# A change to a kernel

A Trainium2 kernel in raw Bass. Each change is traced through the code before it is run; then its result is given, and at the end why.

## The inputs

From the reference program:

~~~python
kernel_name = 'mk_vit_tower_cls_d1_tok_img512_r4_7e84dc'
~~~

The reference program's inputs, by name, type and shape:

~~~text
x: float32 [16, 96, 96, 3]
cls_tok: float32 [1, 1, 128]
L0_tok_conv_w: float32 [16, 16, 15, 128]
L0_tok_conv_b: float32 [128]
L0_tok_gamma: float32 [128]
L0_tok_beta: float32 [128]
L0_tok_dense_w: float32 [128, 128]
L0_tok_dense_b: float32 [128]
L0_attn_Wqkv: float32 [384, 128]
L0_attn_gamma: float32 [384]
L0_attn_beta: float32 [384]
L0_attn_Wproj: float32 [128, 128]
L0_attn_bproj: float32 [128]
L0_ffn_router_w: float32 [128, 8]
L0_ffn_w1: float32 [8, 128, 512]
L0_ffn_b1: float32 [8, 512]
L0_ffn_w2: float32 [8, 512, 128]
L0_ffn_b2: float32 [8, 128]
L0_ffn_gamma: float32 [8, 128]
L0_ffn_beta: float32 [8, 128]
~~~

## The kernel

This version passes the check below. Parts that the changes do not touch are left out, as marked.

~~~python
from contextlib import ExitStack
import numpy as np
import concourse.bass as bass
from concourse import mybir
F32 = mybir.dt.float32
BF16 = mybir.dt.bfloat16
F32R = mybir.dt.float32r
ALU = mybir.AluOpType
ACT = mybir.ActivationFunctionType
AX = mybir.AxisListType
B, IMG, CH, PATCH, D = 16, 96, 3, 16, 128
SIDE = IMG // PATCH
NP = SIDE * SIDE
NT = NP + 1
TOK = B * NT
PTOK = B * NP
TILES = -(-TOK // 128)
PAD = TILES * 128
HEADS, HD = 8, 16
E, F = 8, 512
FT = F // 128
BANK = 512
HALVES = (slice(0, TOK // 2), slice(TOK // 2, TOK))
ORDER = (0, 1, 2, 6, 7, 3, 4, 5)
PCUTS = ((0, BANK), (BANK, PTOK))
XROW = (IMG + 2) * CH
K_FIRST = (B // 2 - 1) * NT + 64
RNE = float(2 ** 23)
TIE = float(2 ** -22)
CAP = 4.0
V_B1, V_B2, V_CONVB, V_TG, V_TB, V_DENSEB, V_AG, V_AB, V_BPROJ, V_CLS, NV = 0, 32, 40, 41, 42, 43, 44, 47, 50, 51, 52
C_ID, C_CENTRE, C_NOT_LAST, C_NOT_FIRST, C_EVEN, C_ODD, C_RANK, C_TOP, C_BOTTOM, C_EPS, C_KEEP, C_TIE, CN = \
    0, 128, 256, 257, 258, 259, 260, 268, 269, 270, 273, 275, 276
EPS = (1e-3, 1e-5, 1e-6)
# ... lines 35 to 51 left out
class Steps:
    def __init__(self, eng, sem):
        self.eng, self.sem, self.n = eng, sem, 0
    def mark(self, ins):
        self.n += 1
        ins.then_inc(self.sem, 1)
    def wait(self):
        self.eng.wait_ge(self.sem, self.n)
    def then(self, ins):
        self.mark(ins)
        self.wait()
def vit_layer(nc, consts, x, cls_tok, conv_w, conv_b, tok_g, tok_b, dense_w, dense_b, wqkv, attn_g, attn_b,
              wproj, bproj, router_w, w1, b1, w2, b2, ffn_g, ffn_b, out):
    with ExitStack() as ctx:
        def sb(name, shape, dt=F32):
            return ctx.enter_context(nc.sbuf_tensor(name, shape, dt))
        def sem(name):
            return ctx.enter_context(nc.semaphore(name))
        cst = sb("cst", [128, CN])
# ... lines 71 to 77 left out
        vecT = sb("vecT", [128, NV])
# ... lines 79 to 94 left out
        H = sb("H", [128, B, NT])
# ... lines 96 to 101 left out
        bnst = sb("bnst", [128, 3, 2, 6])
        bnmv = sb("bnmv", [128, 3, 2])
        bn_s = sb("bn_s", [128, 8, 3])
        bn_scale = sb("bn_scale", [128, 3])
        bn_shift = sb("bn_shift", [128, 3])
# ... lines 107 to 109 left out
        A = sb("A", [128, 4, B // 2, 2 * NT], BF16)
# ... lines 111 to 114 left out
        L = sb("L", [128, TILES, E])
# ... lines 116 to 130 left out
        with ExitStack() as scope:
            def room(name, shape, dt=F32):
                return scope.enter_context(nc.sbuf_tensor(name, shape, dt))
# ... lines 134 to 136 left out
            XT = room("XT", [128, 8, PTOK])
# ... lines 138 to 149 left out
        with ExitStack() as scope:
            pre = scope.enter_context(nc.sbuf_tensor("pre", [128, 3, TOK], F32))
            pre2 = scope.enter_context(nc.sbuf_tensor("pre2", [128, 3, TOK], F32))
            spk = scope.enter_context(nc.sbuf_tensor("spk", [128, TOK], F32))
            spk2 = scope.enter_context(nc.sbuf_tensor("spk2", [128, TOK], F32))
            av0 = scope.enter_context(nc.sbuf_tensor("av0", [128, 4, 4, NT], F32))
# ... lines 156 to 158 left out
        PS = ctx.enter_context(nc.psum_tensor("PS", [128, 8, BANK], F32))
        def wide(bank, cols):
            return PS[:, bank:bank + 2, :].rearrange("p b n -> p (b n)")[:, 0:cols]
        def halves(bank):
            return PS[:, bank:bank + 2, 0:TOK // 2]
        def in_halves(row):
            return row.rearrange("p (h n) -> p h n", h=2)
        def tile5(bank, t, rows=128):
            return PS[0:rows, bank + t // 4, (t % 4) * 128:(t % 4) * 128 + 128]
        s_cst, s_x, s_vec = sem("s_cst"), [sem("s_x0"), sem("s_x1")], sem("s_vec")
# ... lines 169 to 190 left out
        qkv_ps, bn_var, bn_root, bn_ok, pre_ok, spike_ok = (sem(n) for n in
                                                            ("qkv_ps", "bn_var", "bn_root", "bn_ok", "pre_ok", "spike_ok"))
# ... lines 193 to 202 left out
        dve_own, pool_own, act_own = sem("dve_own"), sem("pool_own"), sem("act_own")
        def gather(copy, k):
            m, c = k // 3, k % 3
            pix = xin[:, 1 + 8 * m:9 + 8 * m, CH:CH + IMG * CH].rearrange("p r (j w c) -> p j r w c", w=PATCH, c=CH)
            return copy(own_px[:, k, :, :].rearrange("p j (r w) -> p j r w", w=PATCH), pix[:, :, :, :, c])
        block = ctx.enter_context(nc.Block())
        @block.sync
        def _(sp):
            bands = x.rearrange("b (i r) w c -> (b i) r (w c)", r=PATCH)
            wq = conv_w.rearrange("i j c d -> (i j) (c d)")
            for m in range(2):
                nc.sync.dma_start(xin[:, 1 + 8 * m:9 + 8 * m, CH:CH + IMG * CH],
                                  bands[:, 8 * m:8 * m + 8, :]).then_inc(s_x[m], 16)
                if m == 0:
                    nc.sync.dma_start(cst[:, :], consts).then_inc(s_cst, 16)
                else:
                    sides = (conv_w[:, 0, 3:6, :], conv_w[:, PATCH - 1, 6:9, :], conv_w[0, :, 9:12, :],
# ... lines 220 to 224 left out
                for s, step in ((0, 0), (1, 1), (2, -1), (3, PATCH), (4, -PATCH)):
                    lo, hi = max(0, 128 * m + step), min(256, 128 * m + 128 + step)
                    nc.sync.dma_start(wsh[lo - step - 128 * m:hi - step - 128 * m, s, m, :],
                                      wq[lo:hi, 3 * s * D:(3 * s + 3) * D]).then_inc(s_w[m][s], 16)
                if m == 0:
                    sp.wait_ge(pads, 2)
# ... lines 231 to 249 left out
            def fill_first(e, slot):
                src = parts[:, e, 0:2, :] if isinstance(e, int) else parts[:, bass.ds(e, 1), 0:2, :].rearrange("p o k f -> p (o k) f")
                nc.sync.dma_start(slot_w[:, slot, 0:2, :].bitcast(F32), src.bitcast(F32)).then_inc(w1_slot[slot], 16)
                nc.sync.dma_start(b1s[:, slot, :], vecT[:, bass.ds(e * FT + V_B1, FT)]).then_inc(b1_slot[slot], 16)
            def fill_second(e, slot):
                src = parts[:, e, 2:4, :] if isinstance(e, int) else parts[:, bass.ds(e, 1), 2:4, :].rearrange("p o k f -> p (o k) f")
                nc.sync.dma_start(slot_w[:, slot, 2:4, :].bitcast(F32), src.bitcast(F32)).then_inc(w2_slot[slot], 16)
            def load(e):
                sp.wait_ge(w2_cen, e + 1)
                nc.sync.dma_start(raw[:, 1, e, :].rearrange("p (f d) -> p f d", d=D),
                                  w2[e + E // 2].rearrange("(f p) d -> p f d", p=128)).then_inc(s_w2[e + E // 2], 16)
                sp.wait_ge(w1_low, e + 1)
                nc.sync.dma_start(raw[:, 0, e, :], w1[e + E // 2]).then_inc(s_w1[e + E // 2], 16)
# ... lines 263 to 292 left out
        def _(pool):
# ... lines 294 to 302 left out
            for side, row, mask in ((2, 0, C_TOP), (3, PATCH + 1, C_BOTTOM)):
                for c in range(CH):
                    nc.gpsimd.tensor_scalar(
                        halo[:, :, c, side, :],
                        xw[:, row, 1:IMG + 1, c].rearrange("p (j w) -> p j w", w=PATCH),
                        cst[0:96, mask:mask + 1], None, ALU.mult).then_inc(halo_ok, 1)
            pool.wait_ge(s_x[0], 16)
            pool.wait_ge(s_x[1], 16)
# ... lines 311 to 317 left out
            pool.wait_ge(tails, 8)
            nc.gpsimd.tensor_scalar(H[:, :, 0], sq[:, 0:B], 0.0, vecT[:, V_CLS:V_CLS + 1], ALU.mult, ALU.add).then_inc(h_ok, 1)
            nc.gpsimd.tensor_scalar(Hc[:, :, 0], sq[:, 0:B], 0.0, vecC[:, V_CLS:V_CLS + 1], ALU.mult, ALU.add).then_inc(h_ok, 1)
            def remainder(part):
                pool.wait_ge(wpart_ok, part + 1)
                left = wrem[:, part - 1, :, :] if part else wtT[:, :, :]
                nc.gpsimd.tensor_tensor(wrem[:, part, :, :], left, wpart[:, part, :, :], ALU.subtract).then_inc(wrem_ok, 1)
            for e in range(E):
                at = e % (E // 2)
# ... lines 327 to 330 left out
                nc.gpsimd.tensor_tensor(cen[:, e % 2, :].rearrange("p (f d) -> p f d", d=D),
                                        raw[:, 1, at, :].rearrange("p (f d) -> p f d", d=D),
                                        w2m[:, e, :].unsqueeze(2).to_broadcast([128, FT, D]), ALU.subtract).then_inc(w2_cen, 1)
                if e < 2:
                    remainder(e)
                pool.wait_ge(s_w1[e], 16)
                pool.wait_ge(w1_high, e + 1)
                nc.gpsimd.tensor_tensor(parts[:, e, 1, :], raw[:, 0, at, :], parts[:, e, 0, :].bitcast(F32),
                                        ALU.subtract).then_inc(w1_low, 1)
                pool.wait_ge(w2_high, e + 1)
                nc.gpsimd.tensor_tensor(parts[:, e, 3, :], cen[:, e % 2, :], parts[:, e, 2, :].bitcast(F32),
                                        ALU.subtract).then_inc(w2_low, 1)
            def low(e, f, begin=False):
                pool.wait_ge(hi_ok, e * FT + (f + 1))
                if not begin:
                    pool.wait_ge(mm2_done, e * FT + (f + 1 - FT))
                nc.gpsimd.tensor_tensor(hs[:, 1, f, :], rel[:, f, :], hs[:, 0, f, :].bitcast(F32),
                                        ALU.subtract).then_inc(lo_pool, 1)
            def gamma(e):
                pool.wait_ge(z_ok, e + 2)
                pool.wait_ge(acc_ok, e + 1)
                row = gbc[:, e:e + 1, :] if isinstance(e, int) else gbc[:, bass.ds(e, 1), :]
                nc.gpsimd.tensor_tensor(zg[:, :, :], z[:, :, :], row.to_broadcast([128, TILES, D]), ALU.mult).then_inc(zg_ok, 1)
            def add(e):
                pool.wait_ge(zg_ok, e + 2)
                nc.gpsimd.tensor_tensor(acc[:, :, :], acc[:, :, :], zg[:, :, :], ALU.add).then_inc(acc_ok, 1)
# ... lines 357 to 376 left out
        def _(pe):
            pe.wait_ge(s_cst, 16)
            def stay_awake(n, bank):
                for _ in range(n):
                    nc.tensor.matmul(PS[:, bank, BANK - 128:BANK], ident, ident, start=True, stop=True)
# ... lines 382 to 394 left out
            def turn_own(k):
                pe.wait_ge(px_dve if k % 3 == 2 else px_act, 1 + k // 3 if k % 3 == 2 else 2 * (k // 3) + k % 3 + 1)
                turn(k)
            for k in range(3):
                turn_own(k)
            stay_awake(3, 5)
            for at, k in enumerate(ORDER):
# ... lines 402 to 417 left out
                if at == 7:
                    pe.wait_ge(small_sb, 2)
                    nc.tensor.matmul(PS[:, 4, 128:128 + NV], centre, vecT[:, :], start=True, stop=True).then_inc(small_ps, 1)
                pe.wait_ge(wk_ok, at + 1)
                pe.wait_ge(xt_sb, k + 1)
# ... lines 423 to 428 left out
            pe.wait_ge(small_sb, 3)
            nc.tensor.matmul(PS[:, 4, 200:201], dw[:, :], vecT[:, V_TB:V_TB + 1], start=True, stop=True).then_inc(small_ps, 1)
            def squares(n, bank):
                for t in range(TILES):
                    if t in (0, 2):
                        pe.wait_ge(sq_ok, 2 * n - 1 + t // 2)
                    mm = nc.tensor.matmul(PS[:, bank, t:t + 1], sq[:, 128 * t:128 * t + 128], ones[:, :], start=True, stop=True)
                mm.then_inc(var_ps, 1)
            def spread(n, bank):
                for t in range(TILES):
                    if t < 3:
                        pe.wait_ge(diag_ok, 3 * (n - 1) + t + 1)
                    else:
                        pe.wait_ge(diag_act, (TILES - 3) * (n - 1) + t - 2)
                    mm = nc.tensor.matmul(tile5(bank, t), twos[:, :], diag[:, t, :], start=True, stop=True)
                mm.then_inc(bc_ps, 1)
            stay_awake(3, 1)
# ... lines 446 to 448 left out
            for v in (1, 0):
                for n, (a, b) in enumerate(PCUTS):
                    mm = nc.tensor.matmul(PS[:, 2 * v + n, 0:b - a], dwg[:, v, :], ysb[:, a:b], start=True, stop=True)
                mm.then_inc(t_ps, 1)
                if v == 1:
                    pe.wait_ge(small_sb, 4)
                    nc.tensor.matmul(PS[:, 4, 202:203], centre, c0[:, 0:1], start=True, stop=True).then_inc(small_ps, 1)
            pe.wait_ge(small_sb, 5)
            stay_awake(3, 7)
            spread(1, 4)
            stay_awake(9, 7)
            squares(2, 6)
            stay_awake(6, 7)
            spread(2, 4)
            stay_awake(8, 7)
            pe.wait_ge(wpart_ok, 3)
            for which, bank in ((1, 0), (0, 2), (2, 6)):
                for n in range(2):
                    pe.wait_ge(xs_ok, n + 1)
                    for part in range(3):
                        mm = nc.tensor.matmul(PS[:, bank + n, 0:TOK // 2], wpart[:, part, which, :], xs[:, HALVES[n]],
                                              start=(part == 0), stop=(part == 2))
                    mm.then_inc(qkv_ps, 1)
            def scores(rnd, banks):
                for p in range(4):
                    pr = 4 * rnd + p
                    for half in range(2):
                        col = NT * (2 * pr + half)
                        for hp in range(4):
                            mm = nc.tensor.matmul(
                                PS[64 * half:64 * half + 64, banks[hp], 2 * NT * p:2 * NT * p + 2 * NT],
                                kvs[32 * hp:32 * hp + 32, 0, col:col + 64], qe[32 * hp:32 * hp + 32, :, col:col + NT],
                                start=True, stop=True)
                mm.then_inc(sc_ps, 1)
            stay_awake(26, 4)
            pe.wait_ge(spike_ok, 3)
            pe.wait_ge(pre_ok, 2)
            scores(0, (0, 1, 2, 3))
            pe.wait_ge(spike_ok, 5)
            for pr in range(B // 2):
                for half in range(2):
                    col = NT * (2 * pr + half)
                    mm = nc.tensor.transpose(PS[64 * half:64 * half + 64, 5, 64 * pr:64 * pr + 64].bitcast(BF16),
                                             kvs[:, 1, col:col + 64], identb[:, :])
            mm.then_inc(vt_ps, 1)
            stay_awake(5, 4)
            pe.wait_ge(vt_sb, 1)
            pe.wait_ge(pre_ok, 3)
            pe.wait_ge(spike_ok, 7)
            scores(1, (4, 5, 6, 7))
            for rnd in range(2):
                pe.wait_ge(sc_sb, 2)
                stay_awake(2, 3)
                for p in range(4):
                    pr = 4 * rnd + p
                    if rnd:
                        pe.wait_ge(sc_sb, 3 + p // 2)
                    for half in range(2):
                        rows = slice(64 * half, 64 * half + NT)
                        for hp in range(4):
                            mm = nc.tensor.matmul(
                                PS[32 * hp:32 * hp + 32, 2 * rnd + half, 2 * NT * p:2 * NT * p + 2 * NT],
                                vtok[rows, pr, 32 * hp:32 * hp + 32], A[rows, hp, pr, :], start=True, stop=True)
                mm.then_inc(av_ps, 1)
            stay_awake(8, 4)
            for which, bank in ((4, 6), (3, 4)):
                for n in range(2):
                    pe.wait_ge(os_ok, n + 1)
                    for part in range(3):
                        mm = nc.tensor.matmul(PS[:, bank + n, 0:TOK // 2], wpart[:, part, which, :],
                                              os_[:, HALVES[n]], start=(part == 0), stop=(part == 2))
                    mm.then_inc(proj_ps, 1)
            stay_awake(2, 1)
            squares(3, 0)
            stay_awake(6, 1)
            spread(3, 2)
            pe.wait_ge(h2_ok, 3)
            for t in range(TILES):
                n = min(128, TOK - 128 * t)
                mm = nc.tensor.transpose(tile5(6, t, n), H[:, :, :].rearrange("p b n -> p (b n)")[:, 128 * t:128 * t + n], ident)
            mm.then_inc(h2t_ps, 1)
            def exact(bank, w, x, start, stop, closed=None, begin=False):
                for n in range(2):
                    if closed is not None:
                        pe.wait_ge(ysum_ok, closed * 2 + (n - 1))
                    for k, (i, j) in enumerate(((0, 0), (1, 0), (0, 1))):
                        if begin and k != 1:
                            pe.wait_ge(x3_low if k else x3_high, n + 1)
                        mm = nc.tensor.matmul(PS[:, bank + n, 0:TOK // 2], w[i], x[j][:, n * TOK // 2:(n + 1) * TOK // 2],
                                              start=start and k == 0, stop=stop and k == 2)
                return mm
            def first(slot, f, begin=False):
                exact(2 * (f % 2), [slot_w[:, slot, k, 128 * f:128 * f + 128] for k in (0, 1)],
                      [X3p[:, k, :] for k in (0, 1)], True, True, begin=begin).then_inc(g_ps, 1)
            def second(slot, f, closed):
                exact(4, [slot_w[:, slot, k, 128 * f:128 * f + 128] for k in (2, 3)],
                      [hs[:, k, f, :] for k in (0, 1)], f == 0, f == FT - 1, closed).then_inc(mm2_done, 1)
            def turn_back(bank=6):
                for t in range(TILES):
                    mm = nc.tensor.transpose(tile5(bank, t), ysum[:, 128 * t:128 * t + 128], ident)
                mm.then_inc(turn_ps, 1)
            def window(pair, slot, begin=False, end=False):
# ... lines 551 to 607 left out
        def _(act):
            def own_pixels(m):
                act.wait_ge(s_x[m], 16)
                for c in (0, 1):
                    gather(nc.scalar.copy, 3 * m + c).then_inc(px_act, 1)
            def evacuate(k):
                rows = 128 if k < 7 else 64
                act.wait_ge(xt_ps, k + 1)
                at = 2 * (k % 2)
                nc.scalar.copy(
                    XT[0:rows, k, :].rearrange("p (q b j) -> p b j q", j=3, b=2),
                    PS[0:rows, at:at + 2, 0:288].rearrange("p b (j q) -> p b j q", j=3)).then_inc(xt_sb, 1)
            act.wait_ge(tails, 1)
            nc.scalar.activation(junk[:, 0, 0:1], ones[:, :], ACT.Sqrt).then_inc(act_own, 1)
            own_pixels(0)
            evacuate(0)
# ... lines 624 to 632 left out
            act.wait_ge(small_ps, 2)
            nc.scalar.copy(vecT[:, :], PS[:, 4, 0:NV]).then_inc(small_sb, 1)
            act.wait_ge(small_ps, 3)
            nc.scalar.copy(vecC[:, :], PS[:, 4, 128:128 + NV]).then_inc(small_sb, 1)
            def bf16_part(part):
                if part:
                    act.wait_ge(wrem_ok, part)
                src = wrem[:, part - 1, :, :] if part else wtT[:, :, :]
                nc.scalar.copy(wpart[:, part, :, :], src).then_inc(wpart_ok, 1)
            def means(e):
                act.wait_ge(s_w2[e], 16)
                for f in range(FT):
                    m = nc.scalar.activation(junk[:, f, :], raw[:, 1, e % (E // 2), 128 * f:128 * f + 128], ACT.Identity,
                                             scale=1.0 / D, accum_out=w2m[:, e, f:f + 1])
                m.then_inc(w2m_ok, 1)
            def high_first(e):
                act.wait_ge(s_w1[e], 16)
                nc.scalar.copy(parts[:, e, 0, :], raw[:, 0, e % (E // 2), :]).then_inc(w1_high, 1)
            def high_second(e):
                act.wait_ge(w2_cen, e + 1)
                nc.scalar.copy(parts[:, e, 2, :], cen[:, e % 2, :]).then_inc(w2_high, 1)
# ... lines 654 to 657 left out
            for half in range(2):
                cols = slice(half * PTOK // 2, (half + 1) * PTOK // 2)
                nc.scalar.activation(sq[:, cols], wide(6, PTOK)[:, cols], ACT.Square,
                                     bias=vecC[:, V_CONVB:V_CONVB + 1]).then_inc(sq_ok, 1)
            nc.scalar.activation(ysb[:, :], wide(6, PTOK), ACT.Identity, bias=vecC[:, V_CONVB:V_CONVB + 1]).then_inc(y_ok, 1)
            act.wait_ge(wcen_ok, 1)
            bf16_part(0)
            act.wait_ge(small_ps, 4)
            nc.scalar.activation(c0[:, 0:1], PS[:, 4, 200:201], ACT.Identity,
                                 bias=vecT[:, V_DENSEB:V_DENSEB + 1]).then_inc(small_sb, 1)
            def root(n):
                act.wait_ge(v_ok, n)
                nc.scalar.activation(r_s[:, :], r_v[:, :], ACT.Sqrt).then_inc(root_ok, 1)
            def last_diagonals(n):
                act.wait_ge(r_ok, n)
                for t in range(3, TILES):
                    nc.scalar.activation(diag[:, t, :], ident, ACT.Copy, scale=r_h[:, t:t + 1]).then_inc(diag_act, 1)
            root(1)
            act.wait_ge(t_ps, 1)
            nc.scalar.copy(h0[:, 1, :], wide(2, PTOK)).then_inc(t_sb, 1)
            act.wait_ge(small_ps, 5)
            nc.scalar.copy(c0[:, 1:2], PS[:, 4, 202:203]).then_inc(small_sb, 1)
            last_diagonals(1)
            tokens = sq[:, 0:TOK].rearrange("p (b n) -> p b n", b=B)
            nc.scalar.activation(tokens[:, :, 0], Hc[:, :, 0], ACT.Square)
            act.wait_ge(t_ps, 2)
            nc.scalar.copy(h0[:, 0, :], wide(0, PTOK)).then_inc(t_sb, 1)
            high_first(0)
            high_second(0)
            high_first(1)
            bf16_part(1)
            act.wait_ge(small_sb, 5)
            h1b = h1[:, :].rearrange("p (b n) -> p b n", b=B)
            for half in range(2):
                act.wait_ge(h0_ok, half + 1)
                b = slice(half * B // 2, (half + 1) * B // 2)
                nc.scalar.activation(tokens[:, b, 1:NT], h1b[:, b, :], ACT.Square, bias=c0[:, 1:2]).then_inc(sq_ok, 1)
            nc.scalar.activation(Hc[:, :, 1:NT], h1b, ACT.Identity, bias=c0[:, 1:2]).then_inc(h_ok, 1)
            root(2)
            high_second(1)
            act.wait_ge(h0_ok, 3)
            nc.scalar.activation(H[:, :, 1:NT], ysb[:, :].rearrange("p (b n) -> p b n", b=B), ACT.Identity,
                                 bias=c0[:, 0:1]).then_inc(h_ok, 1)
            last_diagonals(2)
            bf16_part(2)
            high_first(2)
            means(4)
            high_second(2)
            high_first(3)
            high_first(4)
            act.wait_ge(bn_var, 1)
            nc.scalar.activation(bn_s[:, 0, :], bnmv[:, :, 1], ACT.Sqrt, bias=cst[:, C_EPS + 1:C_EPS + 2]).then_inc(bn_root, 1)
            high_second(3)
            act.wait_ge(bn_ok, 1)
            for which, bank in ((1, 0), (0, 2), (2, 6)):
                nc.scalar.activation(in_halves(pre[:, which, :]), halves(bank), ACT.Relu, scale=bn_scale[:, which:which + 1],
                                     bias=bn_shift[:, which:which + 1]).then_inc(pre_ok, 1)
            high_second(4)
            means(5)
            high_first(5)
            act.wait_ge(vt_ps, 1)
            nc.scalar.copy(vtok[:, :, :].rearrange("p r d -> p (r d)"), PS[:, 5, :].bitcast(BF16)).then_inc(vt_sb, 1)
            high_second(5)
            means(6)
            high_first(6)
            for rnd in range(2):
                act.wait_ge(av_ps, rnd + 1)
                o = PS[:, 2 * rnd, 0:8 * NT].rearrange("p (r e n) -> p r e n", e=2, n=NT)
                nc.scalar.activation(av0[:, 2 * rnd, :, :], o[:, :, 0, :], ACT.Identity, scale=evens[:, 0:1],
                                     bias=cst[:, C_TIE:C_TIE + 1]).then_inc(av_even, 1)
            high_second(6)
            means(7)
            high_first(7)
            for half in range(2):
                act.wait_ge(h2_ok, half + 1)
                cols = slice(half * TOK // 2, (half + 1) * TOK // 2)
                nc.scalar.activation(sq[:, cols], Hc[:, :, :].rearrange("p b n -> p (b n)")[:, cols],
                                     ACT.Square).then_inc(sq_ok, 1)
            root(3)
            last_diagonals(3)
            high_second(7)
            for half in range(2):
                act.wait_ge(x3_ok, half + 1)
                nc.scalar.copy(X3p[:, 0, HALVES[half]], X3[:, HALVES[half]]).then_inc(x3_high, 1)
            act.wait_ge(h2t_ps, 1)
            nc.scalar.copy(acc[:, 0:4, :], PS[:, 6, :].rearrange("p (t d) -> p t d", d=D)).then_inc(acc_ok, 1)
            nc.scalar.copy(acc[0:TOK - 512, 4, :], PS[0:TOK - 512, 7, 0:D]).then_inc(z_ok, 1)
            def relu(e, slot, f, pair, begin=False):
                act.wait_ge(g_ps, e * FT + (f + 1))
                if f == 0:
                    act.wait_ge(b1_slot[slot], pair * 16 + 16)
                if not begin:
                    act.wait_ge(hi_ok, e * FT + (f + 1 - FT))
                    act.wait_ge(lo_pool if f % 2 else lo_dve, e * 2 + (f // 2 - 1))
                nc.scalar.activation(in_halves(rel[:, f, :]), halves(2 * (f % 2)), ACT.Relu, bias=b1s[:, slot, f:f + 1]).then_inc(relu_ok, 1)
            def statistics(e, bank=6):
                act.wait_ge(turn_ps, e + 1)
                for t in range(TILES):
                    nc.scalar.activation(junk[:, t, :], tile5(bank, t), ACT.Square,
                                         accum_out=ssq[:, t:t + 1]).then_inc(ssq_ok, 1)
                act.wait_ge(ssq_ok, e * TILES + TILES)
                nc.scalar.activation(f_s[:, 0, :], ssq[:, :], ACT.Sqrt, scale=1.0 / D,
                                     bias=cst[:, C_EPS + 2:C_EPS + 3]).then_inc(froot, 1)
            def scale(e):
                act.wait_ge(ffac, e + 1)
                act.wait_ge(zg_ok, e + 1)
                for t in range(TILES):
                    zt = nc.scalar.activation(z[:, t, :], tile5(6, t), ACT.Copy, scale=frw[:, t:t + 1])
                zt.then_inc(z_ok, 1)
            def window(pair, slot, begin=False, end=False):
# ... lines 768 to 773 left out
                if end:
                    act.wait_ge(wT_ps, 1)
                    nc.scalar.copy(wT[:, :], wide(0, PAD)[0:E, :]).then_inc(wT_sb, 1)
                else:
                    relu(e + 1, 1 - slot, 1, pair + slot)
                    relu(e + 1, 1 - slot, 2, pair + slot)
# ... lines 780 to 787 left out
            act.wait_ge(gexp, 1)
            nc.scalar.activation(junk[:, 0, 0:1], cst[:, C_EPS:C_EPS + 1], ACT.Sqrt).then_inc(zg_ok, 1)
            act.wait_ge(zg_ok, 1)
            with act.Fori(0, E // 2 - 1) as i:
# ... lines 792 to 799 left out
        def _(dve):
# ... lines 801 to 808 left out
            def own_pixels(m):
                dve.wait_ge(s_x[m], 16)
                gather(nc.vector.tensor_copy, 3 * m + 2).then_inc(px_dve, 1)
            def centred(lo, hi, rows):
                own.then(nc.vector.tensor_reduce(mean8[0:rows, lo:hi], wk[0:rows, lo:hi, :], AX.X, ALU.add))
                own.then(nc.vector.tensor_scalar(nmean8[0:rows, lo:hi], mean8[0:rows, lo:hi], 1.0 / D, None, ALU.mult))
                nc.vector.tensor_tensor(wkc[0:rows, lo:hi, :], wk[0:rows, lo:hi, :],
                                        nmean8[0:rows, lo:hi].unsqueeze(2).to_broadcast([rows, hi - lo, D]),
                                        ALU.subtract).then_inc(wk_ok, hi - lo)
            own_pixels(0)
            dve.wait_ge(s_cst, 16)
            for m in range(2):
                flat = wk[:, 3 * m:3 * m + 3, :].rearrange("p c d -> p (c d)")
                dve.wait_ge(s_w[m][0], 16)
                for s in range(1, 5):
                    dve.wait_ge(s_w[m][s], 16)
                    if s < 3:
                        mask = cst[:, C_NOT_LAST:C_NOT_LAST + 1] if s == 1 else cst[:, C_NOT_FIRST:C_NOT_FIRST + 1]
                        own.then(nc.vector.scalar_tensor_tensor(flat, wsh[:, s, m, :], mask,
                                                                wsh[:, 0, m, :] if s == 1 else flat, ALU.mult, ALU.add))
                    else:
                        own.then(nc.vector.tensor_tensor(flat, wsh[:, s, m, :], flat, ALU.add))
                centred(3 * m, 3 * m + 3, 128)
# ... lines 832 to 838 left out
            dve.wait_ge(small_sb, 2)
            own.then(nc.vector.tensor_scalar(dwg[:, 0, :], dw[:, :], vecT[:, V_TG:V_TG + 1], None, ALU.mult))
            own.then(nc.vector.tensor_reduce(mean8[:, 0:1], dwg[:, 0, :], AX.X, ALU.add))
            own.then(nc.vector.tensor_scalar(nmean8[:, 0:1], mean8[:, 0:1], 1.0 / D, None, ALU.mult))
            nc.vector.tensor_scalar(dwg[:, 1, :], dwg[:, 0, :], nmean8[:, 0:1], None, ALU.subtract).then_inc(dense_ok, 2)
            dve.wait_ge(small_sb, 1)
            own.then(nc.vector.tensor_reduce(mean8[:, 1:2], wtT[:, 3, :], AX.X, ALU.add))
            own.then(nc.vector.tensor_scalar(nmean8[:, 1:2], mean8[:, 1:2], 1.0 / D, None, ALU.mult))
            nc.vector.tensor_scalar(wtT[:, 4, :], wtT[:, 3, :], nmean8[:, 1:2], None, ALU.subtract).then_inc(wcen_ok, 1)
            def row_means(e):
                dve.wait_ge(s_w2[e], 16)
                own.then(nc.vector.tensor_reduce(w2s[:, e, :], raw[:, 1, e % (E // 2), :].rearrange("p (f d) -> p f d", d=D),
                                                 AX.X, ALU.add))
                nc.vector.tensor_scalar(w2m[:, e, :], w2s[:, e, :], 1.0 / D, None, ALU.mult).then_inc(w2m_ok, 1)
            row_means(0)
            row_means(1)
            def factor(n, bank):
                dve.wait_ge(var_ps, n)
                nc.vector.tensor_scalar(r_v[:, :], PS[:, bank, 0:TILES], 1.0 / D, EPS[n - 1], ALU.mult, ALU.add).then_inc(v_ok, 1)
                dve.wait_ge(root_ok, n)
                own.then(nc.vector.reciprocal(r_a[:, :], r_s[:, :]))
                own.then(nc.vector.tensor_tensor(r_b[:, :], r_v[:, :], r_a[:, :], ALU.mult))
                own.then(nc.vector.tensor_tensor(r_c[:, :], r_b[:, :], r_s[:, :], ALU.add))
                nc.vector.reciprocal(r_h[:, :], r_c[:, :]).then_inc(r_ok, 1)
                dve.wait_ge(r_ok, n)
                for t in range(3):
                    nc.vector.tensor_scalar(diag[:, t, :], ident, r_h[:, t:t + 1], None, ALU.mult).then_inc(diag_ok, 1)
            factor(1, 5)
            row_means(2)
            row_means(3)
            dve.wait_ge(bc_ps, 1)
            dve.wait_ge(t_sb, 1)
            for half in range(2):
                cols = slice(half * PTOK // 2, (half + 1) * PTOK // 2)
                nc.vector.tensor_tensor(h1[:, cols], wide(4, PTOK)[:, cols], h0[:, 1, cols], ALU.mult).then_inc(h0_ok, 1)
            dve.wait_ge(t_sb, 2)
            nc.vector.tensor_tensor(ysb[:, :], wide(4, PTOK), h0[:, 0, :], ALU.mult).then_inc(h0_ok, 1)
            factor(2, 6)
            flat_c = Hc[:, :, :].rearrange("p b n -> p (b n)")
            flat_h = H[:, :, :].rearrange("p b n -> p (b n)")
            dve.wait_ge(bc_ps, 2)
            dve.wait_ge(h_ok, 3)
            for half in range(2):
                own.mark(nc.vector.scalar_tensor_tensor(spk[:, HALVES[half]], flat_c[:, HALVES[half]], 0.0,
                                                        wide(4, TOK)[:, HALVES[half]], ALU.max, ALU.mult))
            for half in range(2):
                dve.wait_ge(dve_own, own.n - 1)
                own.mark(nc.vector.tensor_scalar(spk2[:, HALVES[half]], spk[:, HALVES[half]], TIE, CAP, ALU.add, ALU.min))
            for half in range(2):
                dve.wait_ge(dve_own, own.n - 1 + half)
                nc.vector.tensor_scalar(xs[:, HALVES[half]], spk2[:, HALVES[half]], RNE, RNE, ALU.add,
                                        ALU.subtract).then_inc(xs_ok, 1)
            for n, (which, bank) in enumerate(((1, 0), (0, 2), (2, 6))):
                for c in range(2):
                    dve.wait_ge(qkv_ps, 2 * n + c + 1)
                    own.mark(nc.vector.bn_stats(bnst[:, which, c, :], PS[:, bank + c, 0:TOK // 2]))
                own.wait()
                own.mark(nc.vector.bn_aggr(bnmv[:, which, :], bnst[:, which, :, :].rearrange("p c s -> p (c s)")))
            own.wait()
            mean, var = bnmv[:, :, 0], bnmv[:, :, 1]
            bn_v, bn_a, bn_b, bn_c, bn_h, bn_m = (bn_s[:, k, :] for k in range(1, 7))
            nc.vector.tensor_scalar(bn_v, var, EPS[1], None, ALU.add).then_inc(bn_var, 1)
            dve.wait_ge(bn_root, 1)
            dve.wait_ge(bn_var, 1)
            own.then(nc.vector.reciprocal(bn_a, bn_s[:, 0, :]))
            own.then(nc.vector.tensor_tensor(bn_b, bn_v, bn_a, ALU.mult))
            own.then(nc.vector.tensor_tensor(bn_c, bn_b, bn_s[:, 0, :], ALU.add))
            own.then(nc.vector.reciprocal(bn_h, bn_c))
            own.then(nc.vector.scalar_tensor_tensor(bn_scale[:, :], bn_h, 2.0, vecT[:, V_AG:V_AG + 3], ALU.mult, ALU.mult))
            own.then(nc.vector.tensor_tensor(bn_m, mean, bn_scale[:, :], ALU.mult))
            nc.vector.scalar_tensor_tensor(bn_shift[:, :], vecT[:, V_AB:V_AB + 3], TIE, bn_m, ALU.add,
                                           ALU.subtract).then_inc(bn_ok, 1)
            def clip(which, cols):
                own.mark(nc.vector.tensor_scalar(pre2[:, which, cols], pre[:, which, cols], CAP, RNE, ALU.min, ALU.add))
            def round_kv(which, cols, back):
                dve.wait_ge(dve_own, own.n - back)
                nc.vector.tensor_scalar(kvs[:, which // 2, cols], pre2[:, which, cols], RNE, None,
                                        ALU.subtract).then_inc(spike_ok, 1)
            def round_q(cols, back):
                dve.wait_ge(dve_own, own.n - back)
                for half, mask in ((0, C_EVEN), (1, C_ODD)):
                    nc.vector.tensor_scalar(qe[:, half, cols], pre2[:, 0, cols], RNE, cst[:, mask:mask + 1],
                                            ALU.subtract, ALU.mult).then_inc(spike_ok, 1)
            k_first, k_rest = slice(0, K_FIRST), slice(K_FIRST, TOK)
            dve.wait_ge(pre_ok, 1)
            clip(1, k_first)
            clip(1, k_rest)
            round_kv(1, k_first, 1)
            dve.wait_ge(pre_ok, 2)
            clip(0, HALVES[0])
            clip(0, HALVES[1])
            round_q(HALVES[0], 1)
            dve.wait_ge(pre_ok, 3)
            clip(2, slice(0, TOK))
            round_kv(1, k_rest, 3)
            round_kv(2, slice(0, TOK), 0)
            round_q(HALVES[1], 1)
            for rnd in range(2):
                dve.wait_ge(sc_ps, rnd + 1)
                for two in range(2):
                    pr = 4 * rnd + 2 * two
                    nc.vector.tensor_scalar(A[:, :, pr:pr + 2, :].rearrange("p g r n -> p g (r n)"),
                                            PS[:, 4 * rnd:4 * rnd + 4, 4 * NT * two:4 * NT * two + 4 * NT], CAP, None,
                                            ALU.min).then_inc(sc_sb, 1)
            for rnd in range(2):
                o = [PS[:, 2 * rnd + half, 0:8 * NT].rearrange("p (r e n) -> p r e n", e=2, n=NT) for half in range(2)]
                dve.wait_ge(av_ps, rnd + 1)
                own.mark(nc.vector.tensor_scalar(av0[:, 2 * rnd + 1, :, :], o[1][:, :, 0, :], evens[:, 0:1], TIE,
                                                 ALU.mult, ALU.add))
                for half in (1, 0):
                    if half:
                        own.wait()
                    else:
                        dve.wait_ge(av_even, rnd + 1)
                    own.mark(nc.vector.scalar_tensor_tensor(av[:, 8 * rnd + half:8 * rnd + 8:2, :], o[half][:, :, 1, :],
                                                            evens[:, 1:2], av0[:, 2 * rnd + half, :, :], ALU.mult, ALU.add))
            for half in range(2):
                dve.wait_ge(dve_own, own.n - (1 if half else 2))
                own.mark(nc.vector.tensor_scalar(av2[:, HALVES[half]], spk[:, HALVES[half]], CAP, RNE, ALU.min, ALU.add))
            for half in range(2):
                dve.wait_ge(dve_own, own.n - 1 + half)
                nc.vector.tensor_scalar(os_[:, HALVES[half]], av2[:, HALVES[half]], RNE, None, ALU.subtract).then_inc(os_ok, 1)
            for half in range(2):
                dve.wait_ge(proj_ps, half + 1)
                cols = slice(half * TOK // 2, (half + 1) * TOK // 2)
                nc.vector.scalar_tensor_tensor(flat_c[:, cols], PS[:, 6 + half, 0:TOK // 2], vecC[:, V_BPROJ:V_BPROJ + 1],
                                               flat_c[:, cols], ALU.add, ALU.add).then_inc(h2_ok, 1)
            dve.wait_ge(proj_ps, 4)
            nc.vector.scalar_tensor_tensor(in_halves(flat_h), halves(4), vecT[:, V_BPROJ:V_BPROJ + 1], in_halves(flat_h),
                                           ALU.add, ALU.add).then_inc(h2_ok, 1)
            factor(3, 0)
            dve.wait_ge(bc_ps, 3)
            for half in range(2):
                nc.vector.tensor_tensor(X3[:, HALVES[half]], wide(2, TOK)[:, HALVES[half]], flat_c[:, HALVES[half]],
                                        ALU.mult).then_inc(x3_ok, 1)
            for half in range(2):
                dve.wait_ge(x3_high, half + 1)
                nc.vector.tensor_tensor(X3p[:, 1, HALVES[half]], X3[:, HALVES[half]], X3p[:, 0, HALVES[half]].bitcast(F32),
                                        ALU.subtract).then_inc(x3_low, 1)
            def split(e, f, begin=False, end=False):
                dve.wait_ge(relu_ok, e * FT + (f + 1))
                if not begin:
                    dve.wait_ge(mm2_done, e * FT + (f + 1 - FT))
                nc.vector.tensor_copy(hs[:, 0, f, :], rel[:, f, :]).then_inc(hi_ok, 1)
                if f % 2 == 0 or end:
                    dve.wait_ge(hi_ok, e * FT + (f + 1))
                    nc.vector.tensor_tensor(hs[:, 1, f, :], rel[:, f, :], hs[:, 0, f, :].bitcast(F32),
                                            ALU.subtract).then_inc(lo_dve, 1)
            def bc(col):
                return col.unsqueeze(2).to_broadcast([128, TILES, E])
# ... lines 989 to 992 left out
            dve.wait_ge(lg_sb, 1)
            rank = cst[:, C_RANK:C_RANK + E].unsqueeze(1).to_broadcast([128, TILES, E])
            def best(level, values, top, pick):
                own.then(nc.vector.tensor_reduce(top, values, AX.X, ALU.max))
                own.then(nc.vector.tensor_tensor(g[0][:, :, :], values, bc(top), ALU.is_equal))
                own.then(nc.vector.tensor_tensor(g[1][:, :, :], g[0][:, :, :], rank, ALU.mult))
                own.then(nc.vector.tensor_reduce(gs[:, 5, :], g[1][:, :, :], AX.X, ALU.max))
                own.then(nc.vector.tensor_tensor(pick, g[1][:, :, :], bc(gs[:, 5, :]), ALU.is_equal))
# ... lines 1001 to 1004 left out
            best(1, g[3][:, :, :], gs[:, 1, :], g[4][:, :, :])
            nc.vector.tensor_tensor(gs[:, 2, :], gs[:, 1, :], gs[:, 0, :], ALU.subtract).then_inc(gap, 1)
            def close_sum(e):
                dve.wait_ge(mm2_done, e * FT + FT)
                if not (isinstance(e, int) and e == 0):
                    dve.wait_ge(turn_ps, e)
                bias = vecC[:, V_B2 + e:V_B2 + e + 1] if isinstance(e, int) else vecC[:, bass.ds(e + V_B2, 1)]
                for half in range(2):
                    cols = slice(half * TOK // 2, (half + 1) * TOK // 2)
                    nc.vector.scalar_tensor_tensor(ysum[:, cols], PS[:, 4 + half, 0:TOK // 2], bias, X3[:, cols], ALU.add,
                                                   ALU.add).then_inc(ysum_ok, 1)
            def finish(e):
                dve.wait_ge(ssq_ok, e * TILES + TILES)
                nc.vector.tensor_scalar(f_s[:, 1, :], ssq[:, :], 1.0 / D, EPS[2], ALU.mult, ALU.add).then_inc(fch, 1)
                dve.wait_ge(froot, e + 1)
                nc.vector.reciprocal(f_s[:, 2, :], f_s[:, 0, :]).then_inc(fch, 1)
                dve.wait_ge(fch, e * 5 + 2)
                nc.vector.tensor_tensor(f_s[:, 3, :], f_s[:, 1, :], f_s[:, 2, :], ALU.mult).then_inc(fch, 1)
                dve.wait_ge(fch, e * 5 + 3)
                nc.vector.tensor_tensor(f_s[:, 4, :], f_s[:, 3, :], f_s[:, 0, :], ALU.add).then_inc(fch, 1)
                dve.wait_ge(fch, e * 5 + 4)
                nc.vector.reciprocal(f_s[:, 5, :], f_s[:, 4, :]).then_inc(fch, 1)
                dve.wait_ge(fch, e * 5 + 5)
                dve.wait_ge(z_ok, e + 1)
# ... lines 1029 to 1031 left out
            def window(e, end=False):
                split(e, 3, end=end)
                finish(e - 1)
                if not end:
                    split(e + 1, 0)
                    split(e + 1, 1)
                close_sum(e)
                if not end:
                    split(e + 1, 2)
# ... lines 1041 to 1070 left out
_INS = ['x', 'cls_tok', 'L0_tok_conv_w', 'L0_tok_conv_b', 'L0_tok_gamma', 'L0_tok_beta', 'L0_tok_dense_w',
        'L0_tok_dense_b', 'L0_attn_Wqkv', 'L0_attn_gamma', 'L0_attn_beta', 'L0_attn_Wproj', 'L0_attn_bproj',
        'L0_ffn_router_w', 'L0_ffn_w1', 'L0_ffn_b1', 'L0_ffn_w2', 'L0_ffn_b2', 'L0_ffn_gamma', 'L0_ffn_beta']
def kernel(**inputs):
    import concourse.bacc as _bacc
    from concourse.bass_utils import run_bass_kernel_spmd as _run
    nc = _bacc.Bacc("TRN2", target_bir_lowering=False, num_devices=1)
    arrays = {"consts_dram": constants()}
    for name in _INS:
        arrays[f"in_{name}_dram"] = np.ascontiguousarray(inputs[name])
    args = [nc.dram_tensor(n, a.shape, F32, kind="ExternalInput").ap() for n, a in arrays.items()]
    out = nc.dram_tensor("out_dram", (B, NT, D), F32, kind="ExternalOutput").ap()
    vit_layer(nc, *args, out)
    r = _run(nc, [arrays], core_ids=[0])
    return r.results[0]["out_dram"]
~~~

## The check

Each version is built for the chip and then run in the instruction-level simulator with its race detector on. The run must end, and the outputs must be finite and agree with the reference within bounds. A version can fail by a data race, a semaphore race, a deadlock, NaN or inf, wrong values, a read of memory that it has not written, or a refusal by the build. The simulator fills memory that was never written with NaN and refuses most reads of bytes that still belong to an earlier tile.

## Change 1, to the kernel above

~~~diff
--- before.py
+++ after.py
@@ -484,7 +484,7 @@
             pe.wait_ge(spike_ok, 3)
             pe.wait_ge(pre_ok, 2)
             scores(0, (0, 1, 2, 3))
-            pe.wait_ge(spike_ok, 5)
+            pe.wait_ge(spike_ok, 7)
             for pr in range(B // 2):
                 for half in range(2):
                     col = NT * (2 * pr + half)
@@ -494,7 +494,7 @@
             stay_awake(5, 4)
             pe.wait_ge(vt_sb, 1)
             pe.wait_ge(pre_ok, 3)
-            pe.wait_ge(spike_ok, 7)
+            pe.wait_ge(spike_ok, 6)
             scores(1, (4, 5, 6, 7))
             for rnd in range(2):
                 pe.wait_ge(sc_sb, 2)
@@ -705,13 +705,18 @@
             high_second(2)
             high_first(3)
             high_first(4)
-            act.wait_ge(bn_var, 1)
-            nc.scalar.activation(bn_s[:, 0, :], bnmv[:, :, 1], ACT.Sqrt, bias=cst[:, C_EPS + 1:C_EPS + 2]).then_inc(bn_root, 1)
+            def bn_roots(lo, hi, n):
+                act.wait_ge(bn_var, n)
+                nc.scalar.activation(bn_s[:, 0, lo:hi], bnmv[:, lo:hi, 1], ACT.Sqrt,
+                                     bias=cst[:, C_EPS + 1:C_EPS + 2]).then_inc(bn_root, 1)
+            bn_roots(0, 2, 1)
             high_second(3)
-            act.wait_ge(bn_ok, 1)
             for which, bank in ((1, 0), (0, 2), (2, 6)):
+                act.wait_ge(bn_ok, 2 if which == 2 else 1)
                 nc.scalar.activation(in_halves(pre[:, which, :]), halves(bank), ACT.Relu, scale=bn_scale[:, which:which + 1],
                                      bias=bn_shift[:, which:which + 1]).then_inc(pre_ok, 1)
+                if which == 1:
+                    bn_roots(2, 3, 2)
             high_second(4)
             means(5)
             high_first(5)
@@ -888,34 +893,63 @@
                 dve.wait_ge(dve_own, own.n - 1 + half)
                 nc.vector.tensor_scalar(xs[:, HALVES[half]], spk2[:, HALVES[half]], RNE, RNE, ALU.add,
                                         ALU.subtract).then_inc(xs_ok, 1)
-            for n, (which, bank) in enumerate(((1, 0), (0, 2), (2, 6))):
-                for c in range(2):
-                    dve.wait_ge(qkv_ps, 2 * n + c + 1)
-                    own.mark(nc.vector.bn_stats(bnst[:, which, c, :], PS[:, bank + c, 0:TOK // 2]))
+            def stats(which, c, n, bank):
+                dve.wait_ge(qkv_ps, 2 * n + c + 1)
+                own.mark(nc.vector.bn_stats(bnst[:, which, c, :], PS[:, bank + c, 0:TOK // 2]))
+            def moments(which):
+                own.mark(nc.vector.bn_aggr(bnmv[:, which, :], bnst[:, which, :, :].rearrange("p c s -> p (c s)")))
+            def norm_steps(lo, hi, n):
+                mean, var = bnmv[:, lo:hi, 0], bnmv[:, lo:hi, 1]
+                root, bn_v, bn_a, bn_b, bn_c, bn_h, bn_m = (bn_s[:, k, lo:hi] for k in range(7))
                 own.wait()
-                own.mark(nc.vector.bn_aggr(bnmv[:, which, :], bnst[:, which, :, :].rearrange("p c s -> p (c s)")))
+                nc.vector.tensor_scalar(bn_v, var, EPS[1], None, ALU.add).then_inc(bn_var, 1)
+                yield
+                dve.wait_ge(bn_root, n)
+                dve.wait_ge(bn_var, n)
+                own.mark(nc.vector.reciprocal(bn_a, root))
+                yield
+                own.wait()
+                own.mark(nc.vector.tensor_tensor(bn_b, bn_v, bn_a, ALU.mult))
+                yield
+                own.wait()
+                own.mark(nc.vector.tensor_tensor(bn_c, bn_b, root, ALU.add))
+                yield
+                own.wait()
+                own.mark(nc.vector.reciprocal(bn_h, bn_c))
+                yield
+                own.wait()
+                own.mark(nc.vector.scalar_tensor_tensor(bn_scale[:, lo:hi], bn_h, 2.0, vecT[:, V_AG + lo:V_AG + hi],
+                                                        ALU.mult, ALU.mult))
+                yield
+                own.wait()
+                own.mark(nc.vector.tensor_tensor(bn_m, mean, bn_scale[:, lo:hi], ALU.mult))
+                yield
+                own.wait()
+                nc.vector.scalar_tensor_tensor(bn_shift[:, lo:hi], vecT[:, V_AB + lo:V_AB + hi], TIE, bn_m, ALU.add,
+                                               ALU.subtract).then_inc(bn_ok, 1)
+                yield
+            stats(1, 0, 0, 0)
+            stats(1, 1, 0, 0)
+            stats(0, 0, 1, 2)
+            moments(1)
+            stats(0, 1, 1, 2)
             own.wait()
-            mean, var = bnmv[:, :, 0], bnmv[:, :, 1]
-            bn_v, bn_a, bn_b, bn_c, bn_h, bn_m = (bn_s[:, k, :] for k in range(1, 7))
-            nc.vector.tensor_scalar(bn_v, var, EPS[1], None, ALU.add).then_inc(bn_var, 1)
-            dve.wait_ge(bn_root, 1)
-            dve.wait_ge(bn_var, 1)
-            own.then(nc.vector.reciprocal(bn_a, bn_s[:, 0, :]))
-            own.then(nc.vector.tensor_tensor(bn_b, bn_v, bn_a, ALU.mult))
-            own.then(nc.vector.tensor_tensor(bn_c, bn_b, bn_s[:, 0, :], ALU.add))
-            own.then(nc.vector.reciprocal(bn_h, bn_c))
-            own.then(nc.vector.scalar_tensor_tensor(bn_scale[:, :], bn_h, 2.0, vecT[:, V_AG:V_AG + 3], ALU.mult, ALU.mult))
-            own.then(nc.vector.tensor_tensor(bn_m, mean, bn_scale[:, :], ALU.mult))
-            nc.vector.scalar_tensor_tensor(bn_shift[:, :], vecT[:, V_AB:V_AB + 3], TIE, bn_m, ALU.add,
-                                           ALU.subtract).then_inc(bn_ok, 1)
+            moments(0)
+            kq, v = norm_steps(0, 2, 1), norm_steps(2, 3, 2)
+            next(kq)
+            stats(2, 0, 2, 6)
+            for _ in kq:
+                pass
+            stats(2, 1, 2, 6)
+            own.wait()
+            moments(2)
+            next(v)
             def clip(which, cols):
                 own.mark(nc.vector.tensor_scalar(pre2[:, which, cols], pre[:, which, cols], CAP, RNE, ALU.min, ALU.add))
-            def round_kv(which, cols, back):
-                dve.wait_ge(dve_own, own.n - back)
+            def round_kv(which, cols):
                 nc.vector.tensor_scalar(kvs[:, which // 2, cols], pre2[:, which, cols], RNE, None,
                                         ALU.subtract).then_inc(spike_ok, 1)
-            def round_q(cols, back):
-                dve.wait_ge(dve_own, own.n - back)
+            def round_q(cols):
                 for half, mask in ((0, C_EVEN), (1, C_ODD)):
                     nc.vector.tensor_scalar(qe[:, half, cols], pre2[:, 0, cols], RNE, cst[:, mask:mask + 1],
                                             ALU.subtract, ALU.mult).then_inc(spike_ok, 1)
@@ -923,16 +957,24 @@
             dve.wait_ge(pre_ok, 1)
             clip(1, k_first)
             clip(1, k_rest)
-            round_kv(1, k_first, 1)
+            next(v)
+            round_kv(1, k_first)
+            next(v)
             dve.wait_ge(pre_ok, 2)
             clip(0, HALVES[0])
+            next(v)
             clip(0, HALVES[1])
-            round_q(HALVES[0], 1)
+            next(v)
+            next(v)
+            round_q(HALVES[0])
+            next(v)
+            next(v)
+            round_kv(1, k_rest)
+            round_q(HALVES[1])
             dve.wait_ge(pre_ok, 3)
             clip(2, slice(0, TOK))
-            round_kv(1, k_rest, 3)
-            round_kv(2, slice(0, TOK), 0)
-            round_q(HALVES[1], 1)
+            own.wait()
+            round_kv(2, slice(0, TOK))
             for rnd in range(2):
                 dve.wait_ge(sc_ps, rnd + 1)
                 for two in range(2):
~~~

### Trace

1. Hunks in order.
   - PE, transposes: `spike_ok` 5 becomes 7.
   - PE, second scores: 7 becomes 6.
   - ACT: the single root over `bnmv[:, :, 1]` becomes `bn_roots(0, 2, 1)` and `bn_roots(2, 3, 2)`. The `bn_ok` wait moves into the loop as 1, 1, 2.
   - DVE: the statistics loop becomes `stats`, `moments` and a generator `norm_steps` over `bnst`, `bnmv`, `bn_s`, `bn_scale`, `bn_shift`; banks 0-3, 6, 7.
   - DVE: `round_kv` and `round_q` lose their `dve_own` waits.
   - DVE: the spike section interleaves `next(v)` and reorders the roundings.

2. Increments of `spike_ok`. The new order is `round_kv(1, k_first)` = 1, `round_q(HALVES[0])` = 2, 3, `round_kv(1, k_rest)` = 4, `round_q(HALVES[1])` = 5, 6, `round_kv(2, ...)` = 7.
   - `scores(0)` waits for 3. It reads K columns up to 7*37+64 = 323 = `K_FIRST` and Q columns below 296, which are increments 1 to 3.
   - The transposes read `kvs[:, 1]`, which is increment 7, and they wait for 7.
   - `scores(1)` needs K rest and Q second half, which are 4 to 6. Its wait for 6 follows the wait for 7 on the same queue. The new numbers fit.

3. Does the generator finish, and in time? It has eight yields: `bn_v`, reciprocal, product, sum, reciprocal, scale, `bn_m`, shift. For `kq`, one `next` is followed by the `for`, so all eight run. For `v` the calls are one after `moments(2)`, one after the two K clips, one after `round_kv(1, k_first)`, one after `clip(0, HALVES[0])`, two after `clip(0, HALVES[1])` and two after `round_q(HALVES[0])`. That is eight, so `bn_ok` reaches 2 before `dve.wait_ge(pre_ok, 3)`.

4. Could ACT and DVE block each other?
   - `bn_var` 1 comes before DVE waits for `bn_root` 1, and ACT needs only that.
   - ACT then waits for `bn_ok` 1, given by the end of `kq`.
   - After the K Relu (`pre_ok` 1), ACT waits for `bn_var` 2. DVE gives it in the first `next(v)`, before its own `pre_ok` 1 wait.
   - DVE's `bn_root` 2 wait then follows ACT's second root.
   - `pre_ok` 2 needs only `bn_ok` 1. The last Relu needs `bn_ok` 2, issued before DVE waits for `pre_ok` 3. No cycle appears.

5. PSUM banks. During the K Relu, ACT reads banks 0 and 1, while DVE may read bank 7 in `stats(2, 1, 2, 6)`; these differ. ACT's Q Relu reads banks 2 and 3, whose DVE reads precede `bn_ok` 1. Its V Relu follows `bn_ok` 2, after both V statistics. `scores(0)` overwrites banks 0-3 after `pre_ok` 2, and `scores(1)` takes banks 4-7 after `pre_ok` 3.

6. New slices. `bn_s[:, k, lo:hi]` for k 0 to 6 fits `[128, 8, 3]`. `bn_scale[:, 0:2]` and `[:, 2:3]` together cover three columns, and `vecT[:, V_AG + lo:V_AG + hi]` names the same three columns as before. `root` is column row 0, which ACT writes before the `bn_root` wait. Every normalising step after the second begins with `own.wait()`.

7. The removed `own.wait()` in the statistics. Taking `dve_own` as s on entry, the calls are `stats(1, 0)` (s+1), `stats(1, 1)` (s+2), `stats(0, 0)` (s+3), `moments(1)` (s+4), `stats(0, 1)` (s+5), then `own.wait()`. `moments` is only `own.mark(nc.vector.bn_aggr(...))` and reads `bnst[:, 1, 0, :]` and `bnst[:, 1, 1, :]`, which s+1 and s+2 wrote. Does anything make it wait for s+2? The waits in front of it are `qkv_ps` 1, 2 and 3, counted by PE matmuls, and PE reaches these without any event from these `bn_stats`. The `own.wait()` stands after the reader. So this read-after-write on VectorE has no semaphore edge.

8. Does the intervening `stats(0, 0)` close it? The Trainium skill, on VectorE perf modes, says the drain does not make a same-engine read-after-write safe; it also reports, as a measurement, that one intervening VectorE instruction removed the stale read. That is a timing observation on the chip, not a semaphore. The older code waited even across intervening work: `round_kv(1, k_rest, 3)` waited at `own.n - 3`, and ACT has `act.wait_ge(small_sb, 5)` on its own increment several instructions later. A detector that orders accesses by semaphores sees nothing between s+2 and s+4.

9. The removed `back` waits.
   - `clip(1, k_first)`, `clip(1, k_rest)`, then the second `next(v)`, which waits for `bn_root` 2 and `bn_var` 2 and issues a reciprocal. Both counts come from work issued before the clips or from ACT work independent of them.
   - `round_kv(1, k_first)` then reads `pre2[:, 1, 0:323]`, written by the first clip, with no `dve_own` wait after it. This is a second uncovered read.
   - `round_q(HALVES[0])`: the fifth and sixth `next(v)` run `own.wait()` after both Q clips, so it is covered.
   - `round_kv(1, k_rest)`: the third `next(v)` waited past the K clips.
   - `round_q(HALVES[1])`: covered by the same waits as the first half.
   - `round_kv(2, ...)`: an explicit `own.wait()` stands before it.

10. The other moments. `moments(0)` follows `own.wait()` after `stats(0, 1)`, and `moments(2)` follows `own.wait()` after `stats(2, 1)`. The first `next` of each generator waits for its aggregates. Only steps 7 and 9 leave gaps.

11. Weighing. Counts, progress, banks and slices hold. `moments(1)` reading `bnst[:, 1, 1, :]` is met first, and `round_kv(1, k_first)` reading `pre2` second; both lack an ordering semaphore on every schedule. The forecast is a data race at the K aggregate. What remains uncertain is whether the detector accepts an intervening VectorE instruction as ordering.

Verdict before the run: it fails with a data race (chance of passing: 23 in 100).

### Result

The version failed with a data race.

~~~text
RaceCondition: Single-core race (core 0)
READ(bnst) without proper synchronization with prior op WRITE(bnst) which is DVE instruction #74, but this READ is only synchronized with DVE instructions through #73.
Prior Instruction I-1702 : DVE BNStats wait:S[qkv_ps]>=1 out=[dt.float32@bnst_set+12:[[36, 128], [1, 6]]] in=[dt.float32@PS_set:[[4096, 128], [1, 296]]]  update:S[dve_own]++1
Current Instruction I-1707 : DVE BNStatsAggregate out=[dt.float32@bnmv_set+2:[[6, 128], [1, 2]]] in=[dt.float32@bnst_set+12:[[36, 128], [1, 12]]]  update:S[dve_own]++1
~~~

## Trying a fix

Step 7 found this: prior write #74 is `stats(1, 0, 0, 0)` (`qkv_ps` 1, offset 12, s+1), the current read is `moments(1)`, synchronized only through #73. Both K halves need a wait for s+2. Step 9's unguarded `round_kv(1, k_first)` is mended too, at `own.n - 2`.

~~~diff
--- before.py
+++ after.py
@@ -932,4 +932,5 @@
             stats(1, 1, 0, 0)
             stats(0, 0, 1, 2)
+            dve.wait_ge(dve_own, own.n - 1)
             moments(1)
             stats(0, 1, 1, 2)
@@ -959,4 +960,5 @@
             clip(1, k_rest)
             next(v)
+            dve.wait_ge(dve_own, own.n - 2)
             round_kv(1, k_first)
             next(v)
~~~

Before `moments(1)`, `own.n - 1` is s+2, covering both K statistics. Before `round_kv(1, k_first)`, two marks follow the first clip, `clip(1, k_rest)` and the reciprocal, so `own.n - 2` is that clip. Both waits name increments already issued on the same queue, so neither can deadlock, and uncounted later increments follow the counted ones. The remaining risk is a hidden conflict between left-out lines and the split normalisation or reordered spikes. Chance of passing: 90 in 100.

The patched version passed the check.

The run confirms that the bnst race is gone and that the patch brings no reported fault; the patched version was not run on a chip. Both waits cure: each names the last writer the reader needs, so the increments after it stay uncounted and the interleaving is kept. No run tested the `round_kv(1, k_first)` hunk alone, so its need rests on the code. The printed lines show no other place to mend.

## Why change 1 failed

The rule behind the message: on VectorE, queue order does not order a read after a write for the detector; a wait that covers the writer's increment, directly or through a chain of waits, or an explicit drain must stand between them. Before the change, the old loop ran `own.wait()` ahead of each `bn_aggr`, and `round_kv` carried its own `dve_own` wait.

Chip harm is unclear. The Trainium skill says the drain does not make such a read safe, yet reports that one intervening VectorE instruction removed the stale read in the pairs it measured. Those pairs were a `tensor_reduce` statistic read as a scalar operand, and a `tensor_copy` of the tail of a tile just written. Here `stats(0, 0, 1, 2)` intervenes between a BNStats and a BNStatsAggregate, so carrying the measurement over would be an inference.

The trace in hindsight. Step 7 decided it: it found the moved `own.wait()` and the uncovered aggregate.

Step 4 has a slip: `pre_ok` 2 does not need "only `bn_ok` 1", since ACT first passes `bn_var` 2 in `bn_roots(2, 3, 2)`. DVE gives that in the first `next(v)`, before its `pre_ok` waits, so the step's conclusion stands.

Another slip is in step 11: "reading `bnst[:, 1, 1, :]` is met first". The message names the write at `bnst_set+12`, which is `bnst[:, 1, 0, :]`; both halves lacked the wait.

The result settles the doubt at the end of step 11: the detector does not take an intervening VectorE instruction as ordering.

The second fault of step 9, `round_kv(1, k_first)` reading `pre2`, was never reported: the message names one race, and the patch mended both places at once. Step 7 took `own` to count on `dve_own`, though the line that makes `own` is left out; `update:S[dve_own]++1` in the message bears it out.

To carry over. When a VectorE sequence is reordered to hide waits, list for each same-engine read the semaphore wait that now stands between it and its writer. An intervening instruction, or a wait issued after the reader, is not such a wait for the race detector.
